# A change to a kernel

A Trainium2 kernel in raw Bass. Each change is traced through the code before it is run; then its result is given, and at the end why.

## The inputs

From the reference program:

~~~python
kernel_name = 'mk_lm_tower_d1_tok_ids1024_r4_bd1f98'
~~~

The reference program's inputs, by name, type and shape:

~~~text
x: int32 [32, 128]
L0_tok_emb0: float32 [5000, 256]
L0_tok_emb1: float32 [5000, 64]
L0_tok_emb2: float32 [40000, 16]
L0_tok_emb3: float32 [217735, 4]
L0_tok_proj0: float32 [256, 256]
L0_tok_proj1: float32 [256, 64]
L0_tok_proj2: float32 [256, 16]
L0_tok_proj3: float32 [256, 4]
L0_attn_W_kqv: float32 [256, 768]
L0_attn_b_kqv: float32 [768]
L0_attn_W_proj: float32 [256, 256]
L0_attn_b_proj: float32 [256]
L0_attn_slopes: float32 [16]
L0_ffn_gate_weight: float32 [32, 256]
L0_ffn_gate_up_proj: float32 [32, 384, 256]
L0_ffn_down_proj: float32 [32, 256, 192]
~~~

## The kernel

This version passes the check below. Parts that the changes do not touch are left out, as marked.

~~~python
import concourse.bass as bass
from concourse import mybir
from contextlib import ExitStack
def kernel_body(
    nc: bass.Bass,
    tokens: bass.AP,
    emb0: bass.AP,
    emb1: bass.AP,
    emb2: bass.AP,
    emb3: bass.AP,
    proj0: bass.AP,
    proj1: bass.AP,
    proj2: bass.AP,
    proj3: bass.AP,
    w_kqv: bass.AP,
    b_kqv: bass.AP,
    w_proj: bass.AP,
    b_proj: bass.AP,
    slopes: bass.AP,
    gate_weight: bass.AP,
    gate_up_proj: bass.AP,
    down_proj: bass.AP,
    out: bass.AP,
):
    fp32, bf16, i32 = mybir.dt.float32, mybir.dt.bfloat16, mybir.dt.int32
    ALU = mybir.AluOpType
    ACT = mybir.ActivationFunctionType
    AX = mybir.AxisListType
    P = 128
    NB, S = tokens.shape
    DM = emb0.shape[1]
    KC = DM // P
    NTOK = NB * S
    EMBS = [emb0, emb1, emb2, emb3]
    PROJS = [proj0, proj1, proj2, proj3]
    WIDTHS = [e.shape[1] for e in EMBS]
    STARTS = [sum(WIDTHS[:n]) for n in range(4)]
    FIRST_ID = [sum(e.shape[0] for e in EMBS[:n]) for n in range(4)]
    EW = sum(WIDTHS)
    ER = EW - KC * P
    H = slopes.shape[0]
    D = DM // H
    NC = 4
    HC = H // NC
    PAIRS = P // (2 * D)
    NE, F2, _ = gate_up_proj.shape
    F = F2 // 2
    F1 = F - P
    CAP = 256
    CC = CAP // P
    XW = DM + NE
    NEG = 1e30
    BIG = float(1 << 24)
    EPS = 1e-5
    QSCALE = -float(D) ** -0.5
    def head_of(c, j):
        return (j // 2) * 2 * PAIRS + 2 * c + j % 2
    xrow = nc.dram_tensor("xrow", (NTOK + CAP, XW), fp32).ap()
    counts_dram = nc.dram_tensor("counts_dram", (NB, NE, S), bf16).ap()
    ctx = ExitStack()
    with ctx:
        def sb(name, shape, dt=fp32):
            return ctx.enter_context(nc.sbuf_tensor(name, shape, dt))
        def pb(name, shape, dt=fp32):
            return ctx.enter_context(nc.psum_tensor(name, shape, dt))
        def sem(name):
            return ctx.enter_context(nc.semaphore(name))
        ident = sb("ident", [P, P])
        upper_f = sb("upper_f", [P, P])
        upper = sb("upper", [P, P], bf16)
        ones = sb("ones", [P, P], bf16)
        rel_i = sb("rel_i", [P, S], i32)
        rel = sb("rel", [P, S])
        bias_neg = sb("bias_neg", [P, NC, HC, S])
        slopes_b = sb("slopes_b", [P, H])
        slopes_n = sb("slopes_n", [P, H])
        minus_half = sb("minus_half", [P, 1])
        part_i = sb("part_i", [P, 1], i32)
        part_b = sb("part_b", [P, 1], i32)
        even = sb("even", [P, 1])
        odd = sb("odd", [P, 1])
        ids_rows = sb("ids_rows", [NB, S], i32)
        ids_f = sb("ids_f", [NB, S])
# ... lines 84 to 89 left out
        projT_r = sb("projT_r", [ER, DM])
# ... lines 91 to 99 left out
        wkqv = sb("wkqv", [P, KC, 3 * DM])
        wq = sb("wq", [P, KC, DM])
        wproj = sb("wproj", [P, KC, DM])
        zeros = sb("zeros", [P, CC, XW])
# ... lines 104 to 142 left out
        cum_p = sb("cum_p", [NB, NE, S], bf16)
        slot_i = sb("slot_i", [NB, CAP], i32)
        slot_row = sb("slot_row", [NB, CAP])
        seq_i = sb("seq_i", [NB, 1], i32)
        seq_col = sb("seq_col", [NB, 2], bf16)
        slotp_i = sb("slotp_i", [P, CC], i32)
        slotp = sb("slotp", [P, CC])
        spare = sb("spare", [P, CC])
        before = sb("before", [NB, 2, CAP])
        onehot = sb("onehot", [NB, 2, CAP], bf16)
# ... lines 153 to 163 left out
        gu = sb("gu", [P, 2, F2 // P, DM])
        dn = sb("dn", [P, 2, KC, F])
        guT = sb("guT", [P, 2, KC, F2])
# ... lines 167 to 172 left out
        bank = [pb(f"bank{n}", [P, 512]) for n in range(8)]
# ... lines 174 to 179 left out
        yT_ps, ln1T_ps = bank[5][:, 0:DM], bank[5][:, 0:DM]
        proj_ps = bank[6][:, 0:DM]
        logit_ps = bank[6][:, 256:256 + NE]
        cnt_ps = bank[6][0:NE, 384:384 + S]
        y_ps = bank[7][:, 0:H * (D + 1)].rearrange("p (h d) -> p h d", h=H)
        gate_ps, mixed_ps, up_ps = bank[0][:, 0:CAP], bank[1][:, 0:CAP], bank[2][:, 0:CAP]
        eo_ps = bank[3]
        guT_ps = bank[4:6]
        dnT_ps = bank[6]
        xgT_ps = bank[7]
        weights_in = sem("weights_in")
        ids_in = sem("ids_in")
        small_in = sem("small_in")
        pool_const = sem("pool_const")
        pool_step = sem("pool_step")
        ids_float = sem("ids_float")
        setup_T = sem("setup_T")
        dve_step = sem("dve_step")
        ids_ready = sem("ids_ready")
        setup_ready = sem("setup_ready")
        zeros_ready = sem("zeros_ready")
        spare_out = sem("spare_out")
        emb_clear = sem("emb_clear")
        idx_copied = sem("idx_copied")
        gathered = [sem(f"gathered{n}") for n in range(2)]
        embT_done = sem("embT_done")
# ... lines 206 to 252 left out
        cnt_copied = sem("cnt_copied")
        h1_out = [sem(f"h1_out{n}") for n in range(2)]
        row_out = [sem(f"row_out{n}") for n in range(2)]
        cnt_out = [sem(f"cnt_out{n}") for n in range(2)]
        cum_in = sem("cum_in")
        cum_clear = sem("cum_clear")
        p1_left = sem("p1_left")
        before_ready = sem("before_ready")
        onehot_ready = sem("onehot_ready")
        rows_done = sem("rows_done")
        count_ready = sem("count_ready")
        row_a = sem("row_a")
        row_b = sem("row_b")
        row_c = sem("row_c")
        rows_ready = sem("rows_ready")
# ... lines 268 to 270 left out
        gu_in = [sem(f"gu_in{n}") for n in range(2)]
        dn_in = [sem(f"dn_in{n}") for n in range(2)]
        guT_done = sem("guT_done")
        dnT_done = sem("dnT_done")
        wT_copied_act = sem("wT_copied_act")
        wT_copied_dve = sem("wT_copied_dve")
# ... lines 277 to 281 left out
        hT_ready = sem("hT_ready")
        eo_done = sem("eo_done")
        eo_ready = sem("eo_ready")
        added = [sem(f"added{n}") for n in range(2)]
        block = ctx.enter_context(nc.Block())
        AHEAD, BEHIND = 3, 3
        FULL_LO, FULL_HI = BEHIND + 3, NB - AHEAD - 1
        def steps(eng, step):
            for i in range(-AHEAD, FULL_LO):
                step(i, i % 2, lambda lag, i=i: 0 <= i + lag < NB)
            with eng.Fori(FULL_LO // 2, FULL_HI // 2) as t:
                for par in range(2):
                    step(2 * t + par, par, lambda lag: True)
            for i in range(FULL_HI, NB + BEHIND):
                step(i, i % 2, lambda lag, i=i: 0 <= i + lag < NB)
        def known(v):
            return isinstance(v, int)
        def wait(eng, s, v):
            if not known(v) or v > 0:
                eng.wait_ge(s, v)
        @block.sync
        def _(sp):
            sp.dma_start(ids_rows[:], tokens).then_inc(ids_in, 16)
            for n in range(4):
                sp.dma_start(proj_rows[:, :, STARTS[n]:STARTS[n] + WIDTHS[n]],
                             PROJS[n].rearrange("(c p) d -> p c d", p=P)).then_inc(small_in, 16)
            sp.dma_start(gate_rows[:], gate_weight).then_inc(small_in, 16)
            sp.dma_start(bias_rows[:], b_kqv.rearrange("(c p) -> c p", p=P)).then_inc(small_in, 16)
            sp.dma_start(slopes_b[:], slopes.partition_broadcast(P)).then_inc(small_in, 16)
            sp.dma_start(wkqv[:], w_kqv.rearrange("(c p) n -> p c n", p=P)).then_inc(weights_in, 16)
            sp.dma_start(wproj[:], w_proj.rearrange("(c p) n -> p c n", p=P)).then_inc(weights_in, 16)
            sp.dma_start(vbias[:], b_kqv[2 * DM:3 * DM].partition_broadcast(P)).then_inc(weights_in, 16)
            sp.dma_start(pbias[:], b_proj.partition_broadcast(P)).then_inc(weights_in, 16)
            sp.wait_ge(zeros_ready, 1)
            sp.dma_start(xrow[NTOK:NTOK + CAP, :].rearrange("(c p) w -> p c w", p=P), zeros[:]).then_inc(spare_out, 16)
            sp.dma_start(out[NTOK:NTOK + CAP, :].rearrange("(c p) w -> p c w", p=P),
                         zeros[:, :, 0:DM]).then_inc(spare_out, 16)
            def step(i, par, has):
                if has(-3):
                    b, p = i - 3, 1 - par
                    wait(sp, row_ready, b + 1)
                    sp.dma_start(xrow[bass.ds(b * S, S), :], xr[:, p, :]).then_inc(row_out[p], 16)
                if has(-1):
                    b, p = i - 1, 1 - par
                    wait(sp, h1_ready, b + 1)
                    sp.dma_start(out[bass.ds(b * S, S), :], h1[:, p, :]).then_inc(h1_out[p], 16)
                if has(-3):
                    b, p = i - 3, 1 - par
                    wait(sp, cnt_copied, b + 1)
                    sp.dma_start(counts_dram[bass.ds(b, 1), :, :].rearrange("b e s -> e (b s)"),
                                 cnt[:, p, :]).then_inc(cnt_out[p], 16)
            steps(sp, step)
            for n in range(2):
                sp.wait_ge(cnt_out[n], 16 * NB // 2)
            sp.dma_start(cum[:], counts_dram).then_inc(cum_in, 16)
            sp.wait_ge(cum_clear, 1)
            sp.dma_start(cum_p[1:NB, :, :], counts_dram[0:NB - 1, :, :]).then_inc(cum_in, 16)
            def load(e, p, t):
                if not (known(e) and e < 2):
                    wait(sp, guT_done, e - 1)
                    wait(sp, dnT_done, e - 1)
                rows = gate_up_proj[bass.ds(e, 1), :, :].rearrange("e (a f) h -> f (e a) h", a=2)
                sp.dma_start(gu[:, p, 0:3:2, :], rows[0:P, :, :]).then_inc(gu_in[p], 16)
                for a in range(2):
                    sp.dma_start(gu[a * F1:(a + 1) * F1, p, 1, :], rows[P:F, a, :]).then_inc(gu_in[p], 16)
                sp.dma_start(dn[:, p, :, :], down_proj[bass.ds(e, 1), :, :].rearrange("e (c p) f -> p (e c) f", p=P)
                             ).then_inc(dn_in[p], 16)
            load(0, 0, 0)
            load(1, 1, 0)
            with sp.Fori(1, NE // 2) as t:
                for p in range(2):
                    load(2 * t + p, p, t)
            for n in range(2):
                sp.wait_ge(added[n], 16 * CC * NE // 2)
        @block.gpsimd
        def _(pool):
# ... lines 358 to 364 left out
            nc.gpsimd.iota(slotp_i[:], pattern=[[P, CC]], base=0, channel_multiplier=1)
            pool.wait_ge(pool_step, 2)
            nc.gpsimd.affine_select(out=ident[:], in_=ident[:], compare_op=ALU.not_equal, fill=1.0, base=0,
                                    pattern=[[-1, P]], channel_multiplier=1)
            nc.gpsimd.affine_select(out=upper_f[:], in_=upper_f[:], compare_op=ALU.is_ge, fill=0.0, base=0,
                                    pattern=[[1, P]], channel_multiplier=-1).then_inc(pool_const, 1)
            def prepare_gather(b, p, t):
                wait(pool, embT_done, b - 1)
                wait(pool, gathered[p], 64 * t)
                nc.gpsimd.tensor_copy(idx[:, p, :], ids_all[:, bass.ds(b, 1), :].rearrange("p b n -> p (b n)")
                                      ).then_inc(idx_copied, 1)
                nc.gpsimd.memset(emb[:, p, :], 0.0).then_inc(emb_clear, 1)
                wait(pool, emb_clear, b + 1)
                wait(pool, idx_copied, b + 1)
            def gather(p):
                for n in range(4):
                    nc.gpsimd.indirect_dma_start(
                        out=emb[:, p, STARTS[n]:STARTS[n] + WIDTHS[n]], out_offset=None, in_=EMBS[n],
                        in_offset=bass.IndirectOffsetOnAxis(ap=idx[:, p, n:n + 1], axis=0),
                        bounds_check=EMBS[n].shape[0] - 1, oob_is_err=False).then_inc(gathered[p], 16)
            def step(i, par, has, t):
                if has(3):
                    prepare_gather(i + 3, 1 - par, t(3))
                if has(0):
                    b, p = i, par
                    wait(pool, h_copied, b + 1)
                    wait(pool, h1_ready, b - 1)
                    nc.gpsimd.tensor_tensor(hb[:, p, :], h_all[:, bass.ds(b, 1), :].rearrange("p b n -> p (b n)"),
                                            pbias[:], ALU.add).then_inc(hb_ready, 1)
                if has(3):
                    gather(1 - par)
                if has(2):
                    b, p = i + 2, par
                    wait(pool, var1_ready, b + 1)
                    nc.gpsimd.tensor_tensor(rs1[:, p, :], ve1[:, p, :], minus_half[:], ALU.pow).then_inc(rs1_ready, 1)
                if has(-1):
                    b, p = i - 1, 1 - par
                    wait(pool, var2_ready, b + 1)
                    nc.gpsimd.tensor_tensor(rs2[:, p, :], ve2[:, p, :], minus_half[:], ALU.pow).then_inc(rs2_ready, 1)
            pool.wait_ge(ids_ready, 1)
            pool.wait_ge(weights_in, 64)
            for i in range(-AHEAD, FULL_LO):
                step(i, i % 2, lambda lag, i=i: 0 <= i + lag < NB, lambda lag, i=i: (i + lag) // 2)
            with pool.Fori(FULL_LO // 2, FULL_HI // 2) as t:
                for par in range(2):
                    step(2 * t + par, par, lambda lag: True, lambda lag: t + (par + lag) // 2)
            for i in range(FULL_HI, NB + BEHIND):
                step(i, i % 2, lambda lag, i=i: 0 <= i + lag < NB, lambda lag, i=i: (i + lag) // 2)
            pool.wait_ge(spare_out, 32)
            for n in range(2):
                pool.wait_ge(row_out[n], 16 * NB // 2)
                pool.wait_ge(h1_out[n], 16 * NB // 2)
            def fetch(e, p, t):
                wait(pool, rows_ready, e + 1)
                wait(pool, xg_in[p], 16 * CC * t)
                wait(pool, xgT_done, e - 1)
                wait(pool, wcol_ready, e - 1)
                nc.gpsimd.tensor_copy(gidx[:, p, :], rows_all[:, bass.ds(e, 1), :].rearrange("p e c -> p (e c)")
                                      ).then_inc(gidx_copied, 1)
                pool.wait_ge(spare_out, 32)
                wait(pool, gidx_copied, e + 1)
                for c in range(CC):
                    nc.gpsimd.indirect_dma_start(
# ... lines 428 to 457 left out
        def _(act):
            def exps(i, p, c):
                wait(act, min_ready, NC * i + c + 1)
                for j in range(HC):
                    last = nc.scalar.activation(sc[:, p, c, j, :], sc[:, p, c, j, :], ACT.Exp,
                                                bias=mn[:, p, c, j:j + 1], scale=-1.0)
                last.then_inc(prob_ready, 1)
            def probT_copy(i, c):
                wait(act, probT_done, NC * i + c + 1)
                wait(act, pv_done, NC * i + c - 1)
                nc.scalar.copy(pT[:, c % 2, :, :], probT_ps[c % 2][:].rearrange("p (j s) -> p j s", j=HC)
                               ).then_inc(probT_copied, 1)
            def step(i, par, has):
                if has(2):
                    b, p = i + 2, par
                    wait(act, embT_done, b + 1)
                    nc.scalar.copy(embT[:, p, 0:KC * P], embT_ps[:, 0:KC * P])
                    nc.scalar.copy(embT[0:ER, p, KC * P:], embT_ps[0:ER, KC * P:(KC + 1) * P]).then_inc(embT_copied, 1)
                if has(0):
                    exps(i, par, 0)
                if has(-3):
                    b, p = i - 3, 1 - par
                    wait(act, nmax_ready, b + 1)
                    nc.scalar.activation(ex[:, p, :], logits[:, p, :], ACT.Exp, bias=nmax[:, p, :]).then_inc(ex_ready, 1)
                if has(2):
                    b = i + 2
                    wait(act, h_done, b + 1)
                    nc.scalar.copy(h_all[:, bass.ds(b, 1), :].rearrange("p b n -> p (b n)"), h_ps).then_inc(h_copied, 1)
                if has(0):
                    exps(i, par, 1)
                if has(1):
                    b, p = i + 1, 1 - par
                    wait(act, ln1T_done, b + 1)
                    nc.scalar.copy(ln1T[:, p, :], ln1T_ps).then_inc(ln1T_copied, 1)
                if has(0):
                    probT_copy(i, 0)
                if has(-1):
                    b, p = i - 1, 1 - par
                    wait(act, yT_done, b + 1)
                    nc.scalar.copy(yT[:, p, :], yT_ps).then_inc(yT_copied, 1)
                if has(0):
                    exps(i, par, 2)
                    probT_copy(i, 1)
                    exps(i, par, 3)
                    probT_copy(i, 2)
                if has(-2):
                    b, p = i - 2, par
                    wait(act, ln2T_done, b + 1)
                    nc.scalar.copy(ln2T[:, p, :], ln2T_ps).then_inc(ln2T_copied, 1)
                if has(0):
                    probT_copy(i, 3)
            steps(act, step)
            def weights(e, p):
                wait(act, guT_done, e + 1)
                nc.scalar.copy(guT[:, p, 0, :], guT_ps[0][:, 0:F2])
                wait(act, dnT_done, e + 1)
                nc.scalar.copy(dnT[:, p, 0, :], dnT_ps[:, 0:DM])
                nc.scalar.copy(dnT[0:F1, p, 1, :], dnT_ps[0:F1, DM:2 * DM]).then_inc(wT_copied_act, 1)
                wait(act, xgT_done, e + 1)
                nc.scalar.copy(xgT[:, p, :, :], xgT_ps[:].rearrange("p (c s) -> p c s", c=KC)).then_inc(xgT_copied, 1)
            def silus(e):
                wait(act, gate_done, 3 * e + 2)
                wait(act, hT_ready, e)
                nc.scalar.activation(silu_a[:], gate_ps, ACT.Silu)
                nc.scalar.activation(silu_b[:], mixed_ps[0:F1, :], ACT.Silu).then_inc(silu_ready, 1)
            weights(0, 0)
            silus(0)
# ... lines 525 to 534 left out
        def _(dve):
            v = nc.vector
            chain = [0]
            def link(ins):
                chain[0] += 1
                ins.then_inc(dve_step, 1)
                dve.wait_ge(dve_step, chain[0])
            v.memset(zeros[:], 0.0).then_inc(zeros_ready, 1)
            v.memset(ones[:], 1.0)
            v.memset(seen[:, 1, :], 0.0)
            v.memset(vv[:, :, :, D:D + 1], 1.0)
            v.memset(cum_p[:], 0.0).then_inc(cum_clear, 1)
            dve.wait_ge(ids_in, 16)
            v.tensor_copy(ids_f[:], ids_rows[:]).then_inc(ids_float, 1)
            dve.wait_ge(pool_const, 1)
            v.tensor_copy(upper[:], upper_f[:])
            v.tensor_copy(rel[:], rel_i[:])
            v.tensor_copy(slot_row[:], slot_i[:])
            v.memset(seq_col[:, 1:2], 1.0)
            v.tensor_copy(seq_col[:, 0:1], seq_i[:])
            v.tensor_copy(slotp[:], slotp_i[:])
            v.tensor_scalar(spare[:], slotp_i[:], float(NTOK - P), None, ALU.add)
            link(v.tensor_scalar(part_b[:], part_i[:], D, None, ALU.bitwise_and))
            link(v.tensor_scalar(even[:], part_b[:], 0.0, None, ALU.is_equal))
            v.tensor_scalar(odd[:], even[:], -1.0, 1.0, ALU.mult, ALU.add)
            dve.wait_ge(setup_T, 1)
            link(v.tensor_copy(ids_t[:], bank[3][:, 0:NB]))
            for n in range(4):
                v.tensor_scalar(low[:, n, :], ids_t[:], float(FIRST_ID[n]), BIG, ALU.is_lt, ALU.mult)
                last = v.tensor_scalar(shifted[:, n, :], ids_t[:], -float(FIRST_ID[n]), None, ALU.add)
            link(last)
            v.tensor_tensor(ids_all[:].rearrange("p b n -> p n b"), low[:], shifted[:], ALU.add).then_inc(ids_ready, 1)
            dve.wait_ge(setup_T, 2)
            v.tensor_copy(projT[:], bank[0][:].rearrange("p (c n) -> p c n", c=KC))
            v.tensor_copy(projT_r[:], bank[1][0:ER, 0:DM])
            v.tensor_copy(gateT[:], bank[2][:, 0:KC * NE].rearrange("p (c n) -> p c n", c=KC))
            link(v.tensor_copy(bias_t[:], bank[2][:, 128:128 + 3 * KC]))
            v.tensor_scalar(qbias[:], bias_t[:, KC:2 * KC], QSCALE, None, ALU.mult)
            v.tensor_scalar(kbias_even[:], bias_t[:, 0:KC], even[:], None, ALU.mult)
            v.tensor_scalar(kbias_odd[:], bias_t[:, 0:KC], odd[:], None, ALU.mult)
            dve.wait_ge(weights_in, 64)
            v.tensor_scalar(wq[:], wkqv[:, :, DM:2 * DM], QSCALE, None, ALU.mult)
            link(v.tensor_scalar(slopes_n[:], slopes_b[:], -1.0, None, ALU.mult))
            for c in range(NC):
                for j in range(HC):
                    n = head_of(c, j)
                    last = v.tensor_scalar(bias_neg[:, c, j, :], rel[:], slopes_n[:, n:n + 1], None, ALU.mult)
            link(last)
            link(v.tensor_scalar(rel[:], rel[:], 0.0, NEG, ALU.is_gt, ALU.mult))
            for c in range(NC):
                for j in range(HC):
                    last = v.tensor_tensor(bias_neg[:, c, j, :], bias_neg[:, c, j, :], rel[:], ALU.add)
            last.then_inc(setup_ready, 1)
            dve.wait_ge(setup_ready, 1)
            def scores(i, p, c):
                n = NC * i + c
                wait(dve, score_done, n + 1)
                if c == 0:
                    wait(dve, pv_done, NC * (i - 1))
                v.tensor_tensor(sc[:, p, c, :, :], score_ps[c % 2][:].rearrange("p (j s) -> p j s", j=HC),
                                bias_neg[:, c, :, :], ALU.add).then_inc(score_read, 1)
                wait(dve, score_read, n + 1)
                v.tensor_reduce(mn[:, p, c, :], sc[:, p, c, :, :], axis=AX.X, op=ALU.min).then_inc(min_ready, 1)
            def variance(st, mv, ve, b, mv_done, var_ready):
                v.bn_aggr(mv, st).then_inc(mv_done, 1)
                wait(dve, mv_done, b + 1)
                v.tensor_scalar(ve, mv[:, 1:2], EPS, None, ALU.add).then_inc(var_ready, 1)
            def step(i, par, has, t):
                if has(0):
                    scores(i, par, 0)
                    wait(dve, v_done, i + 1)
                    wait(dve, pv_done, NC * (i - 1))
                    v.tensor_tensor(vv[:, par, :, 0:D], v_ps.rearrange("p (h d) -> p h d", h=H),
                                    vbias[:].rearrange("p (h d) -> p h d", h=H), ALU.add).then_inc(v_ready, 1)
                if has(-3):
                    b, p = i - 3, 1 - par
# ... lines 611 to 685 left out
                if has(-3):
                    b, p = i - 3, 1 - par
                    wait(dve, cnt_done, b + 1)
                    wait(dve, cnt_out[p], 16 * t(-3))
                    v.tensor_scalar(cnt[:, p, :], cnt_ps, float(CAP), None, ALU.min).then_inc(cnt_copied, 1)
                if has(-1):
                    b, p = i - 1, 1 - par
                    wait(dve, rs2_ready, b + 1)
                    wait(dve, row_out[p], 16 * t(-1))
                    v.tensor_scalar(xr[:, p, 0:DM], h1[:, p, :], mv2[:, p, 0:1], rs2[:, p, :],
                                    ALU.subtract, ALU.mult).then_inc(ln2_ready, 1)
            for i in range(-AHEAD, FULL_LO):
                step(i, i % 2, lambda lag, i=i: 0 <= i + lag < NB, lambda lag, i=i: (i + lag) // 2)
            with dve.Fori(FULL_LO // 2, FULL_HI // 2) as t:
                for par in range(2):
                    step(2 * t + par, par, lambda lag: True, lambda lag: t + (par + lag) // 2)
            for i in range(FULL_HI, NB + BEHIND):
                step(i, i % 2, lambda lag, i=i: 0 <= i + lag < NB, lambda lag, i=i: (i + lag) // 2)
            dve.wait_ge(cum_in, 32)
            def spread(e, p):
                wait(dve, onehot_ready, e - 1)
                v.tensor_scalar(before[:, p, :], slot_row[:], cum_p[:, bass.ds(e, 1), S - 1:S].rearrange("b e s -> b (e s)"),
                                None, ALU.is_lt).then_inc(before_ready, 1)
                wait(dve, before_ready, e + 1)
                wait(dve, rows_done, e - 1)
                v.scalar_tensor_tensor(onehot[:, p, :], slot_row[:],
                                       cum[:, bass.ds(e, 1), S - 1:S].rearrange("b e s -> b (e s)"),
                                       before[:, p, :], ALU.is_lt, ALU.subtract).then_inc(onehot_ready, 1)
            cumrow_ps = eo_ps[:, 0:CC * S].rearrange("p (c s) -> p c s", c=CC)
            base_ps = eo_ps[:, CC * S:CC * S + 2 * CC].rearrange("p (c k) -> p c k", c=CC)
            def number(e, p):
                wait(dve, rows_done, e + 1)
                for c in range(CC):
                    v.tensor_scalar(le[:, p, c, :], cumrow_ps[:, c, :], slotp[:, c:c + 1], None, ALU.is_le, ALU.add,
                                    accum_out=nle[:, p, c:c + 1])
                v.tensor_tensor(t_a[:, p, :], base_ps[:, :, 1], spare[:], ALU.mult).then_inc(row_a, 1)
                wait(dve, row_a, e + 1)
                v.tensor_tensor(t_b[:, p, :], spare[:], t_a[:, p, :], ALU.subtract).then_inc(row_b, 1)
                v.tensor_tensor(t_c[:, p, :], base_ps[:, :, 0], nle[:, p, :], ALU.add).then_inc(row_c, 1)
                wait(dve, row_b, e + 1)
                wait(dve, row_c, e + 1)
                v.tensor_tensor(rows_all[:, bass.ds(e, 1), :].rearrange("p e c -> p (e c)"), t_b[:, p, :], t_c[:, p, :],
                                ALU.add).then_inc(rows_ready, 1)
            def weights(e, p):
                wait(dve, guT_done, e + 1)
                v.tensor_copy(guT[:, p, 1, :], guT_ps[1][:, 0:F2]).then_inc(wT_copied_dve, 1)
            def take_weights(e, p, t):
                wait(dve, xg_in[p], 16 * CC * (t + 1))
                wait(dve, eo_ready, e - 1)
                v.tensor_copy(wcol[:, p, :], xg[:, p, :, bass.ds(e + DM, 1)].rearrange("p c o -> p (c o)")
                              ).then_inc(wcol_ready, 1)
            def gates(e):
                wait(dve, silu_ready, e + 1)
                wait(dve, gate_done, 3 * e + 3)
                wait(dve, eo_done, e)
                v.tensor_tensor(hT_a[:], silu_a[:], up_ps, ALU.mult)
                v.tensor_tensor(hT_b[:], silu_b[:], mixed_ps[F1:P, :], ALU.mult).then_inc(hT_ready, 1)
            def weigh(e, p, t):
                wait(dve, eo_done, e + 1)
                wait(dve, wcol_ready, e + 1)
                wait(dve, added[p], 16 * CC * t)
                for c in range(CC):
                    last = v.tensor_scalar(eo[:, p, c, :], eo_ps[:, c * DM:(c + 1) * DM], wcol[:, p, c:c + 1], None,
                                           ALU.mult)
                last.then_inc(eo_ready, 1)
            spread(0, 0)
            number(0, 0)
            spread(1, 1)
            number(1, 1)
            weights(0, 0)
            take_weights(0, 0, 0)
            def expert(e, p, t, ids, more):
                if ids:
                    spread(e + 2, p)
                gates(e)
                if ids:
                    number(e + 2, p)
                if more:
                    weights(e + 1, 1 - p)
                    take_weights(e + 1, 1 - p, t + p)
                weigh(e, p, t)
# ... lines 767 to 774 left out
        def _(pe):
            mm, tr = nc.tensor.matmul, nc.tensor.transpose
            pe.wait_ge(pool_const, 1)
            pe.wait_ge(ids_float, 1)
            tr(bank[3][:, 0:NB], ids_f[:], ident[0:NB, 0:NB]).then_inc(setup_T, 1)
            pe.wait_ge(small_in, 16 * 7)
            for c in range(KC):
                for r in range(KC):
                    tr(bank[0][:, c * DM + r * P:c * DM + (r + 1) * P], proj_rows[:, r, c * P:(c + 1) * P], ident[:])
            for r in range(KC):
                tr(bank[1][0:ER, r * P:(r + 1) * P], proj_rows[:, r, KC * P:EW], ident[:])
                tr(bank[2][:, r * NE:(r + 1) * NE], gate_rows[:, r * P:(r + 1) * P], ident[0:NE, 0:NE])
            tr(bank[2][:, 128:128 + 3 * KC], bias_rows[:], ident[0:3 * KC, 0:3 * KC]).then_inc(setup_T, 1)
            pe.wait_ge(setup_ready, 1)
            def transposed(dst, src, done):
                for c in range(KC):
                    last = tr(dst[:, c * P:(c + 1) * P], src[:, c * P:(c + 1) * P], ident[:])
                last.then_inc(done, 1)
            def score(i, p, c):
                n = NC * i + c
                if c == 0:
                    wait(pe, qk_ready, i + 1)
                wait(pe, score_read, n - 1)
                if c == 1:
                    wait(pe, v_ready, i + 1)
                rows = slice(2 * D * c, 2 * D * (c + 1))
                for r in range(KC):
                    last = mm(score_ps[c % 2][:, r * 2 * S:(r + 1) * 2 * S], qT[rows, p, r, :],
                              kT[rows, p, r, :, :].rearrange("p a s -> p (a s)"), start=True, stop=True)
                last.then_inc(score_done, 1)
            def probT(i, p, c):
                n = NC * i + c
                wait(pe, prob_ready, n + 1)
                wait(pe, probT_copied, n - 1)
                for j in range(HC):
                    last = tr(probT_ps[c % 2][:, j * S:(j + 1) * S], sc[:, p, c, j, :], ident[:])
                last.then_inc(probT_done, 1)
            def pv(i, p, c):
                if c == 0:
                    wait(pe, v_ready, i + 1)
                    wait(pe, y_ready, i)
                wait(pe, probT_copied, NC * i + c + 1)
                for j in range(HC):
                    n = head_of(c, j)
                    last = mm(y_ps[:, n, :], pT[:, c % 2, j, :], vv[:, p, n, :], start=True, stop=True)
                last.then_inc(pv_done, 1)
            def qk(i, par, n, w):
                b, p = i + 1, 1 - par
                if n == 0:
                    wait(pe, ln1T_copied, b + 1)
                    wait(pe, score_read, NC * b - 1)
                for r in range(KC):
                    o = (n * KC + r) * S
                    for c in range(KC):
                        last = mm(bank[0][:, o:o + S], w[:, c, r * P:(r + 1) * P],
                                  ln1T[:, p, c * P:(c + 1) * P], start=(c == 0), stop=(c == KC - 1))
                if n == 1:
                    last.then_inc(qk_done, 1)
            def step(i, par, has, t):
# ... lines 834 to 903 left out
                if has(-3):
                    b, p = i - 3, 1 - par
                    wait(pe, seen_ready, b + 1)
                    wait(pe, cnt_copied, b)
                    wait(pe, logit_copied, b + 1)
                    wait(pe, h1_ready, min(b + 3, NB) if known(b) else b + 3)
                    mm(cnt_ps, mask[:, p, :], upper[:], start=True, stop=False)
                    mm(cnt_ps, seen[:, 1 - p, :], ones[:], start=False, stop=True).then_inc(cnt_done, 1)
                if has(-2):
                    b, p = i - 2, par
                    wait(pe, ln2T_copied, b + 1)
                    wait(pe, logit_copied, b)
                    wait(pe, cnt_copied, b - 1)
                    wait(pe, h1_ready, min(b + 2, NB) if known(b) else b + 2)
                    for c in range(KC):
                        last = mm(logit_ps, ln2T[:, p, c * P:(c + 1) * P], gateT[:, c, :], start=(c == 0), stop=(c == KC - 1))
                    last.then_inc(logit_done, 1)
            for i in range(-AHEAD, FULL_LO):
                step(i, i % 2, lambda lag, i=i: 0 <= i + lag < NB, lambda lag, i=i: (i + lag) // 2)
            with pe.Fori(FULL_LO // 2, FULL_HI // 2) as t:
                for par in range(2):
                    step(2 * t + par, par, lambda lag: True, lambda lag: t + (par + lag) // 2)
            for i in range(FULL_HI, NB + BEHIND):
                step(i, i % 2, lambda lag, i=i: 0 <= i + lag < NB, lambda lag, i=i: (i + lag) // 2)
            pe.wait_ge(cnt_copied, NB)
            pe.wait_ge(cum_in, 32)
            def rows(e, p):
                wait(pe, onehot_ready, e + 1)
                wait(pe, rows_ready, e)
                wait(pe, eo_ready, e - 2)
                for c in range(CC):
                    mm(eo_ps[:, c * S:(c + 1) * S], onehot[:, p, c * P:(c + 1) * P],
                       cum[:, bass.ds(e, 1), :].rearrange("b e s -> b (e s)"), start=True, stop=True)
                for c in range(CC):
                    o = CC * S + 2 * c
                    last = mm(eo_ps[:, o:o + 2], onehot[:, p, c * P:(c + 1) * P], seq_col[:], start=True, stop=True)
                last.then_inc(rows_done, 1)
            def weightsT(e, p, t):
                wait(pe, gu_in[p], 48 * (t + 1))
                wait(pe, wT_copied_act, e)
                wait(pe, wT_copied_dve, e)
                for c in range(KC):
                    for m in range(F2 // P):
                        last = tr(guT_ps[c][:, m * P:(m + 1) * P], gu[:, p, m, c * P:(c + 1) * P], ident[:])
                last.then_inc(guT_done, 1)
                wait(pe, dn_in[p], 16 * (t + 1))
                for c in range(KC):
                    tr(dnT_ps[:, c * P:(c + 1) * P], dn[:, p, c, 0:P], ident[:])
                    last = tr(dnT_ps[0:F1, DM + c * P:DM + (c + 1) * P], dn[:, p, c, P:F], ident[:])
                last.then_inc(dnT_done, 1)
            def tokensT(e, p, t):
                wait(pe, xg_in[p], 16 * CC * (t + 1))
                for k in range(KC):
                    for c in range(CC):
                        last = tr(xgT_ps[:, k * CAP + c * P:k * CAP + (c + 1) * P], xg[:, p, c, k * P:(k + 1) * P], ident[:])
                last.then_inc(xgT_done, 1)
            def gate_up(e, p):
                wait(pe, wT_copied_act, e + 1)
                wait(pe, wT_copied_dve, e + 1)
                wait(pe, xgT_copied, e + 1)
                for m, dst in enumerate((gate_ps, mixed_ps, up_ps)):
                    for k in range(KC):
                        last = mm(dst, guT[:, p, k, m * P:(m + 1) * P], xgT[:, p, k, :], start=(k == 0), stop=(k == KC - 1))
                    last.then_inc(gate_done, 1)
            def down(e, p):
                wait(pe, hT_ready, e + 1)
                wait(pe, eo_ready, e)
                wait(pe, rows_ready, min(e + 3, NE) if known(e) else e + 3)
                for c in range(CC):
                    cs = slice(c * P, (c + 1) * P)
                    o = eo_ps[:, c * DM:(c + 1) * DM]
                    mm(o, hT_a[:, cs], dnT[:, p, 0, :], start=True, stop=False)
                    last = mm(o, hT_b[:, cs], dnT[0:F1, p, 1, :], start=False, stop=True)
                last.then_inc(eo_done, 1)
            rows(0, 0)
            rows(1, 1)
            weightsT(0, 0, 0)
            tokensT(0, 0, 0)
            def expert(e, p, t, ids, more):
                gate_up(e, p)
                if ids:
                    rows(e + 2, p)
                if more:
                    weightsT(e + 1, 1 - p, t + p)
                    tokensT(e + 1, 1 - p, t + p)
                down(e, p)
            for p in range(2):
                expert(p, p, 0, True, True)
            with pe.Fori(1, NE // 2 - 1) as t:
                for p in range(2):
# ... lines 994 to 996 left out
_INS = ['x', 'L0_tok_emb0', 'L0_tok_emb1', 'L0_tok_emb2', 'L0_tok_emb3', 'L0_tok_proj0', 'L0_tok_proj1', 'L0_tok_proj2',
        'L0_tok_proj3', 'L0_attn_W_kqv', 'L0_attn_b_kqv', 'L0_attn_W_proj', 'L0_attn_b_proj', 'L0_attn_slopes',
        'L0_ffn_gate_weight', 'L0_ffn_gate_up_proj', 'L0_ffn_down_proj']
_SPARE = 256
def kernel(**inputs):
# ... lines 1002 to 1007 left out
    for name in _INS:
        a = _np.ascontiguousarray(inputs[name])
        arrays[f"in_{name}_dram"] = a
        args.append(nc.dram_tensor(f"in_{name}_dram", a.shape, _mybir.dt.from_np(a.dtype), kind="ExternalInput").ap())
    nb, s = inputs['x'].shape
    dm = inputs['L0_tok_emb0'].shape[1]
    args.append(nc.dram_tensor("out_0_dram", (nb * s + _SPARE, dm), _mybir.dt.float32, kind="ExternalOutput").ap())
# ... lines 1015 to 1018 left out
~~~

## The check

Each version is built for the chip and then run in the instruction-level simulator with its race detector on. The run must end, and the outputs must be finite and agree with the reference within bounds. A version can fail by a data race, a semaphore race, a deadlock, NaN or inf, wrong values, a read of memory that it has not written, or a refusal by the build. The simulator fills memory that was never written with NaN and refuses most reads of bytes that still belong to an earlier tile. The race detector takes semaphore waits and drains, with what follows from them, as order. Queue order serves between TensorE's matmuls and transposes, except in the row-tile case below; on another engine it does not order a compute instruction's write after an earlier compute instruction's read, whatever the distance. It also counts as data races, when nothing orders them, two engines on one PSUM bank and 32-partition quadrant, reads included; two matmuls from different row tiles of one tiling mode into one bank and quadrant; and two Pool instructions in which different Q7 cores both read or both write the same 16 partitions, the cores being counted from each operand's start partition. A wait on an engine's compute instruction covers its earlier compute instructions. Most reads of SBUF or PSUM bytes last written under another tensor's name are refused, padding included.

## Change 1, to the kernel above

~~~diff
--- before.py
+++ after.py
@@ -71,6 +71,7 @@
         ones = sb("ones", [P, P], bf16)
         rel_i = sb("rel_i", [P, S], i32)
         rel = sb("rel", [P, S])
+        later = sb("later", [P, S])
         bias_neg = sb("bias_neg", [P, NC, HC, S])
         slopes_b = sb("slopes_b", [P, H])
         slopes_n = sb("slopes_n", [P, H])
@@ -183,6 +184,8 @@
         cnt_ps = bank[6][0:NE, 384:384 + S]
         y_ps = bank[7][:, 0:H * (D + 1)].rearrange("p (h d) -> p h d", h=H)
         gate_ps, mixed_ps, up_ps = bank[0][:, 0:CAP], bank[1][:, 0:CAP], bank[2][:, 0:CAP]
+        cumrow_ps = bank[2][:, CAP:CAP + CC * S].rearrange("p (c s) -> p c s", c=CC)
+        base_ps = bank[1][:, CAP:CAP + 2 * CC].rearrange("p (c k) -> p c k", c=CC)
         eo_ps = bank[3]
         guT_ps = bank[4:6]
         dnT_ps = bank[6]
@@ -196,6 +199,7 @@
         setup_T = sem("setup_T")
         dve_step = sem("dve_step")
         ids_ready = sem("ids_ready")
+        proj_ready = sem("proj_ready")
         setup_ready = sem("setup_ready")
         zeros_ready = sem("zeros_ready")
         spare_out = sem("spare_out")
@@ -256,7 +260,7 @@
         cnt_out = [sem(f"cnt_out{n}") for n in range(2)]
         cum_in = sem("cum_in")
         cum_clear = sem("cum_clear")
-        p1_left = sem("p1_left")
+        slots_ready = sem("slots_ready")
         before_ready = sem("before_ready")
         onehot_ready = sem("onehot_ready")
         rows_done = sem("rows_done")
@@ -316,6 +320,18 @@
             sp.dma_start(xrow[NTOK:NTOK + CAP, :].rearrange("(c p) w -> p c w", p=P), zeros[:]).then_inc(spare_out, 16)
             sp.dma_start(out[NTOK:NTOK + CAP, :].rearrange("(c p) w -> p c w", p=P),
                          zeros[:, :, 0:DM]).then_inc(spare_out, 16)
+            def load(e, p, t):
+                if not (known(e) and e < 2):
+                    wait(sp, guT_done, e - 1)
+                    wait(sp, dnT_done, e - 1)
+                rows = gate_up_proj[bass.ds(e, 1), :, :].rearrange("e (a f) h -> f (e a) h", a=2)
+                sp.dma_start(gu[:, p, 0:3:2, :], rows[0:P, :, :]).then_inc(gu_in[p], 16)
+                for a in range(2):
+                    sp.dma_start(gu[a * F1:(a + 1) * F1, p, 1, :], rows[P:F, a, :]).then_inc(gu_in[p], 16)
+                sp.dma_start(dn[:, p, :, :], down_proj[bass.ds(e, 1), :, :].rearrange("e (c p) f -> p (e c) f", p=P)
+                             ).then_inc(dn_in[p], 16)
+            load(0, 0, 0)
+            load(1, 1, 0)
             def step(i, par, has):
                 if has(-3):
                     b, p = i - 3, 1 - par
@@ -334,20 +350,7 @@
             for n in range(2):
                 sp.wait_ge(cnt_out[n], 16 * NB // 2)
             sp.dma_start(cum[:], counts_dram).then_inc(cum_in, 16)
-            sp.wait_ge(cum_clear, 1)
             sp.dma_start(cum_p[1:NB, :, :], counts_dram[0:NB - 1, :, :]).then_inc(cum_in, 16)
-            def load(e, p, t):
-                if not (known(e) and e < 2):
-                    wait(sp, guT_done, e - 1)
-                    wait(sp, dnT_done, e - 1)
-                rows = gate_up_proj[bass.ds(e, 1), :, :].rearrange("e (a f) h -> f (e a) h", a=2)
-                sp.dma_start(gu[:, p, 0:3:2, :], rows[0:P, :, :]).then_inc(gu_in[p], 16)
-                for a in range(2):
-                    sp.dma_start(gu[a * F1:(a + 1) * F1, p, 1, :], rows[P:F, a, :]).then_inc(gu_in[p], 16)
-                sp.dma_start(dn[:, p, :, :], down_proj[bass.ds(e, 1), :, :].rearrange("e (c p) f -> p (e c) f", p=P)
-                             ).then_inc(dn_in[p], 16)
-            load(0, 0, 0)
-            load(1, 1, 0)
             with sp.Fori(1, NE // 2) as t:
                 for p in range(2):
                     load(2 * t + p, p, t)
@@ -402,8 +405,9 @@
                     wait(pool, var2_ready, b + 1)
                     nc.gpsimd.tensor_tensor(rs2[:, p, :], ve2[:, p, :], minus_half[:], ALU.pow).then_inc(rs2_ready, 1)
             pool.wait_ge(ids_ready, 1)
-            pool.wait_ge(weights_in, 64)
             for i in range(-AHEAD, FULL_LO):
+                if i == 0:
+                    pool.wait_ge(weights_in, 64)
                 step(i, i % 2, lambda lag, i=i: 0 <= i + lag < NB, lambda lag, i=i: (i + lag) // 2)
             with pool.Fori(FULL_LO // 2, FULL_HI // 2) as t:
                 for par in range(2):
@@ -506,6 +510,8 @@
                     nc.scalar.copy(ln2T[:, p, :], ln2T_ps).then_inc(ln2T_copied, 1)
                 if has(0):
                     probT_copy(i, 3)
+            act.wait_ge(zeros_ready, 1)
+            nc.scalar.copy(cum_p[0:1, :, :], zeros[0:1, 0, 0:S].unsqueeze(1).to_broadcast([1, NE, S])).then_inc(cum_clear, 1)
             steps(act, step)
             def weights(e, p):
                 wait(act, guT_done, e + 1)
@@ -539,24 +545,15 @@
                 chain[0] += 1
                 ins.then_inc(dve_step, 1)
                 dve.wait_ge(dve_step, chain[0])
+            dve.wait_ge(ids_in, 16)
+            v.tensor_copy(ids_f[:], ids_rows[:]).then_inc(ids_float, 1)
             v.memset(zeros[:], 0.0).then_inc(zeros_ready, 1)
             v.memset(ones[:], 1.0)
             v.memset(seen[:, 1, :], 0.0)
             v.memset(vv[:, :, :, D:D + 1], 1.0)
-            v.memset(cum_p[:], 0.0).then_inc(cum_clear, 1)
-            dve.wait_ge(ids_in, 16)
-            v.tensor_copy(ids_f[:], ids_rows[:]).then_inc(ids_float, 1)
             dve.wait_ge(pool_const, 1)
             v.tensor_copy(upper[:], upper_f[:])
-            v.tensor_copy(rel[:], rel_i[:])
-            v.tensor_copy(slot_row[:], slot_i[:])
-            v.memset(seq_col[:, 1:2], 1.0)
-            v.tensor_copy(seq_col[:, 0:1], seq_i[:])
-            v.tensor_copy(slotp[:], slotp_i[:])
-            v.tensor_scalar(spare[:], slotp_i[:], float(NTOK - P), None, ALU.add)
-            link(v.tensor_scalar(part_b[:], part_i[:], D, None, ALU.bitwise_and))
-            link(v.tensor_scalar(even[:], part_b[:], 0.0, None, ALU.is_equal))
-            v.tensor_scalar(odd[:], even[:], -1.0, 1.0, ALU.mult, ALU.add)
+            link(v.tensor_copy(rel[:], rel_i[:]))
             dve.wait_ge(setup_T, 1)
             link(v.tensor_copy(ids_t[:], bank[3][:, 0:NB]))
             for n in range(4):
@@ -564,27 +561,26 @@
                 last = v.tensor_scalar(shifted[:, n, :], ids_t[:], -float(FIRST_ID[n]), None, ALU.add)
             link(last)
             v.tensor_tensor(ids_all[:].rearrange("p b n -> p n b"), low[:], shifted[:], ALU.add).then_inc(ids_ready, 1)
+            v.tensor_scalar(later[:], rel[:], 0.0, NEG, ALU.is_gt, ALU.mult)
+            link(v.tensor_scalar(part_b[:], part_i[:], D, None, ALU.bitwise_and))
+            link(v.tensor_scalar(even[:], part_b[:], 0.0, None, ALU.is_equal))
+            v.tensor_scalar(odd[:], even[:], -1.0, 1.0, ALU.mult, ALU.add)
+            dve.wait_ge(small_in, 16 * 7)
+            link(v.tensor_scalar(slopes_n[:], slopes_b[:], -1.0, None, ALU.mult))
             dve.wait_ge(setup_T, 2)
             v.tensor_copy(projT[:], bank[0][:].rearrange("p (c n) -> p c n", c=KC))
-            v.tensor_copy(projT_r[:], bank[1][0:ER, 0:DM])
+            v.tensor_copy(projT_r[:], bank[1][0:ER, 0:DM]).then_inc(proj_ready, 1)
             v.tensor_copy(gateT[:], bank[2][:, 0:KC * NE].rearrange("p (c n) -> p c n", c=KC))
             link(v.tensor_copy(bias_t[:], bank[2][:, 128:128 + 3 * KC]))
             v.tensor_scalar(qbias[:], bias_t[:, KC:2 * KC], QSCALE, None, ALU.mult)
             v.tensor_scalar(kbias_even[:], bias_t[:, 0:KC], even[:], None, ALU.mult)
             v.tensor_scalar(kbias_odd[:], bias_t[:, 0:KC], odd[:], None, ALU.mult)
-            dve.wait_ge(weights_in, 64)
-            v.tensor_scalar(wq[:], wkqv[:, :, DM:2 * DM], QSCALE, None, ALU.mult)
-            link(v.tensor_scalar(slopes_n[:], slopes_b[:], -1.0, None, ALU.mult))
             for c in range(NC):
                 for j in range(HC):
                     n = head_of(c, j)
-                    last = v.tensor_scalar(bias_neg[:, c, j, :], rel[:], slopes_n[:, n:n + 1], None, ALU.mult)
-            link(last)
-            link(v.tensor_scalar(rel[:], rel[:], 0.0, NEG, ALU.is_gt, ALU.mult))
-            for c in range(NC):
-                for j in range(HC):
-                    last = v.tensor_tensor(bias_neg[:, c, j, :], bias_neg[:, c, j, :], rel[:], ALU.add)
-            last.then_inc(setup_ready, 1)
+                    v.scalar_tensor_tensor(bias_neg[:, c, j, :], rel[:], slopes_n[:, n:n + 1], later[:], ALU.mult, ALU.add)
+            dve.wait_ge(weights_in, 64)
+            v.tensor_scalar(wq[:], wkqv[:, :, DM:2 * DM], QSCALE, None, ALU.mult).then_inc(setup_ready, 1)
             dve.wait_ge(setup_ready, 1)
             def scores(i, p, c):
                 n = NC * i + c
@@ -701,6 +697,16 @@
                     step(2 * t + par, par, lambda lag: True, lambda lag: t + (par + lag) // 2)
             for i in range(FULL_HI, NB + BEHIND):
                 step(i, i % 2, lambda lag, i=i: 0 <= i + lag < NB, lambda lag, i=i: (i + lag) // 2)
+            def weights(e, p):
+                wait(dve, guT_done, e + 1)
+                v.tensor_copy(guT[:, p, 1, :], guT_ps[1][:, 0:F2]).then_inc(wT_copied_dve, 1)
+            v.tensor_copy(slot_row[:], slot_i[:])
+            v.memset(seq_col[:, 1:2], 1.0)
+            v.tensor_copy(seq_col[:, 0:1], seq_i[:])
+            v.tensor_copy(slotp[:], slotp_i[:])
+            v.tensor_scalar(spare[:], slotp_i[:], float(NTOK - P), None, ALU.add).then_inc(slots_ready, 1)
+            dve.wait_ge(slots_ready, 1)
+            weights(0, 0)
             dve.wait_ge(cum_in, 32)
             def spread(e, p):
                 wait(dve, onehot_ready, e - 1)
@@ -711,8 +717,6 @@
                 v.scalar_tensor_tensor(onehot[:, p, :], slot_row[:],
                                        cum[:, bass.ds(e, 1), S - 1:S].rearrange("b e s -> b (e s)"),
                                        before[:, p, :], ALU.is_lt, ALU.subtract).then_inc(onehot_ready, 1)
-            cumrow_ps = eo_ps[:, 0:CC * S].rearrange("p (c s) -> p c s", c=CC)
-            base_ps = eo_ps[:, CC * S:CC * S + 2 * CC].rearrange("p (c k) -> p c k", c=CC)
             def number(e, p):
                 wait(dve, rows_done, e + 1)
                 for c in range(CC):
@@ -726,9 +730,6 @@
                 wait(dve, row_c, e + 1)
                 v.tensor_tensor(rows_all[:, bass.ds(e, 1), :].rearrange("p e c -> p (e c)"), t_b[:, p, :], t_c[:, p, :],
                                 ALU.add).then_inc(rows_ready, 1)
-            def weights(e, p):
-                wait(dve, guT_done, e + 1)
-                v.tensor_copy(guT[:, p, 1, :], guT_ps[1][:, 0:F2]).then_inc(wT_copied_dve, 1)
             def take_weights(e, p, t):
                 wait(dve, xg_in[p], 16 * CC * (t + 1))
                 wait(dve, eo_ready, e - 1)
@@ -752,7 +753,6 @@
             number(0, 0)
             spread(1, 1)
             number(1, 1)
-            weights(0, 0)
             take_weights(0, 0, 0)
             def expert(e, p, t, ids, more):
                 if ids:
@@ -785,7 +785,7 @@
                 tr(bank[1][0:ER, r * P:(r + 1) * P], proj_rows[:, r, KC * P:EW], ident[:])
                 tr(bank[2][:, r * NE:(r + 1) * NE], gate_rows[:, r * P:(r + 1) * P], ident[0:NE, 0:NE])
             tr(bank[2][:, 128:128 + 3 * KC], bias_rows[:], ident[0:3 * KC, 0:3 * KC]).then_inc(setup_T, 1)
-            pe.wait_ge(setup_ready, 1)
+            pe.wait_ge(proj_ready, 1)
             def transposed(dst, src, done):
                 for c in range(KC):
                     last = tr(dst[:, c * P:(c + 1) * P], src[:, c * P:(c + 1) * P], ident[:])
@@ -919,24 +919,23 @@
                         last = mm(logit_ps, ln2T[:, p, c * P:(c + 1) * P], gateT[:, c, :], start=(c == 0), stop=(c == KC - 1))
                     last.then_inc(logit_done, 1)
             for i in range(-AHEAD, FULL_LO):
+                if i == -1:
+                    pe.wait_ge(setup_ready, 1)
                 step(i, i % 2, lambda lag, i=i: 0 <= i + lag < NB, lambda lag, i=i: (i + lag) // 2)
             with pe.Fori(FULL_LO // 2, FULL_HI // 2) as t:
                 for par in range(2):
                     step(2 * t + par, par, lambda lag: True, lambda lag: t + (par + lag) // 2)
             for i in range(FULL_HI, NB + BEHIND):
                 step(i, i % 2, lambda lag, i=i: 0 <= i + lag < NB, lambda lag, i=i: (i + lag) // 2)
-            pe.wait_ge(cnt_copied, NB)
-            pe.wait_ge(cum_in, 32)
             def rows(e, p):
                 wait(pe, onehot_ready, e + 1)
                 wait(pe, rows_ready, e)
-                wait(pe, eo_ready, e - 2)
+                wait(pe, hT_ready, e - 1)
                 for c in range(CC):
-                    mm(eo_ps[:, c * S:(c + 1) * S], onehot[:, p, c * P:(c + 1) * P],
+                    mm(cumrow_ps[:, c, :], onehot[:, p, c * P:(c + 1) * P],
                        cum[:, bass.ds(e, 1), :].rearrange("b e s -> b (e s)"), start=True, stop=True)
                 for c in range(CC):
-                    o = CC * S + 2 * c
-                    last = mm(eo_ps[:, o:o + 2], onehot[:, p, c * P:(c + 1) * P], seq_col[:], start=True, stop=True)
+                    last = mm(base_ps[:, c, :], onehot[:, p, c * P:(c + 1) * P], seq_col[:], start=True, stop=True)
                 last.then_inc(rows_done, 1)
             def weightsT(e, p, t):
                 wait(pe, gu_in[p], 48 * (t + 1))
@@ -961,6 +960,8 @@
                 wait(pe, wT_copied_act, e + 1)
                 wait(pe, wT_copied_dve, e + 1)
                 wait(pe, xgT_copied, e + 1)
+                wait(pe, hT_ready, e)
+                wait(pe, rows_ready, min(e + 2, NE) if known(e) else e + 2)
                 for m, dst in enumerate((gate_ps, mixed_ps, up_ps)):
                     for k in range(KC):
                         last = mm(dst, guT[:, p, k, m * P:(m + 1) * P], xgT[:, p, k, :], start=(k == 0), stop=(k == KC - 1))
@@ -968,23 +969,24 @@
             def down(e, p):
                 wait(pe, hT_ready, e + 1)
                 wait(pe, eo_ready, e)
-                wait(pe, rows_ready, min(e + 3, NE) if known(e) else e + 3)
                 for c in range(CC):
                     cs = slice(c * P, (c + 1) * P)
                     o = eo_ps[:, c * DM:(c + 1) * DM]
                     mm(o, hT_a[:, cs], dnT[:, p, 0, :], start=True, stop=False)
                     last = mm(o, hT_b[:, cs], dnT[0:F1, p, 1, :], start=False, stop=True)
                 last.then_inc(eo_done, 1)
+            weightsT(0, 0, 0)
+            pe.wait_ge(cum_in, 32)
             rows(0, 0)
             rows(1, 1)
-            weightsT(0, 0, 0)
             tokensT(0, 0, 0)
             def expert(e, p, t, ids, more):
                 gate_up(e, p)
+                if more:
+                    weightsT(e + 1, 1 - p, t + p)
                 if ids:
                     rows(e + 2, p)
                 if more:
-                    weightsT(e + 1, 1 - p, t + p)
                     tokensT(e + 1, 1 - p, t + p)
                 down(e, p)
             for p in range(2):
~~~

### Trace

1. Hunks, in order.
   - New SBUF `later`.
   - `cumrow_ps` moves to bank 2 columns 256 on, and `base_ps` to bank 1 columns 256 on; both were in `eo_ps` (bank 3).
   - Semaphores: `proj_ready` is new, and `p1_left` becomes `slots_ready`.
   - SP: `load(0)` and `load(1)` go ahead of the steps, and the `cum_clear` wait goes.
   - Pool: the `weights_in` wait moves to i == 0.
   - ACT: `cum_p` row 0 is copied from `zeros`.
   - DVE setup is reordered, `bias_neg` is built with one `scalar_tensor_tensor`, the slot constants move after the steps, and `weights(0, 0)` moves ahead of the `cum_in` wait.
   - PE: the setup wait splits into `proj_ready` and, at i == -1, `setup_ready`. `pe.wait_ge(cnt_copied, NB)` goes. `rows` waits on `hT_ready`, `gate_up` gains two waits, `down` loses one. `weightsT(0, 0, 0)` goes ahead of the `cum_in` wait, and in `expert` it goes ahead of `rows`.

2. Space and `later`. It adds S fp32 per partition, 512 bytes at S = 128. The omitted allocations prevent a total, and the growth is small. `later` is written from `rel` after `link(v.tensor_copy(rel...))`. Its reader comes after several later `link` waits, and a wait on an engine's compute instruction covers its earlier compute instructions. `slopes_n` is linked too, after `small_in` at 16 * 7 (four proj loads, gate, bias, slopes: seven). Closed.

3. Is `later` arithmetically the old mask? The old form is rel * slopes_n + (rel > 0) * NEG, and the new one is (rel * slopes_n) + later. They match.

4. `cum_p` row 0: does DVE read it in order with the ACT write? ACT waits `zeros_ready` and writes partition 0, broadcasting S zeros over NE; the SP DMA writes partitions 1 to NB-1, which is disjoint. No engine waits on `cum_clear` now. ACT's copy precedes its step instructions, and for instance `ex_ready`, `probT_copied` and `ln1T_copied` are incremented after it. PE waits `probT_copied`, then increments `pv_done`, which DVE awaits in `scores`. So the copy is covered before `spread` reads. Closed.

5. Early loads: `gu` and `dn` are separate tensors with no earlier reader, and the later `load(2)` still waits `guT_done` and `dnT_done` at 1. Counts stay 48 and 16 per trip. Closed.

6. Pool wait: `pbias` is first used under `has(0)`, that is at i = 0, and the wait is just ahead of it. `ids_ready` still guards `idx`. Closed.

7. PE start: can a step at i = -3 or -2 write a bank that DVE is still reading for `gateT` or `bias_t` (bank 2, after `proj_ready`)? The bank names for `embT_ps`, `h_ps` and `v_ps` are in omitted lines, so this stays undecided. Visible `qk` writes bank 0 at i = -1, after `setup_ready`. `projT` and `projT_r` are covered by `proj_ready`.

8. Slot constants: `spare` increments `slots_ready`, DVE waits for 1, and this covers `slot_row`, `seq_col` and `slotp`. PE reads `seq_col` in `rows(0)` after `onehot_ready` at 1, which DVE increments later. Closed.

9. Banks 1 and 2 in the expert phase. `rows(e+2)` writes them inside expert e, after `gate_up(e)`. DVE reads `up_ps` (bank 2) and `mixed_ps` (bank 1) in `gates(e)`, and ACT reads `mixed_ps` for `silu_b`. `wait(pe, hT_ready, e - 1)` with e+2 gives hT_ready ≥ e+1, so `gates(e)` is finished, and it waited on `silu_ready`. In the other direction, `number(e+2)` reads both banks, and `gate_up(e+1)` waits `rows_ready` at e+3, which is after `number(e+2)`. For e = 0 it waits 2, after `number(1)`; for the last expert `min` caps it at NE. The matmul groups of `gate_up` close before `rows` issues, so no open group loses its has_written bits. Closed.

10. Deadlock over the new waits? Expert 0: `gate_up(0)` needs `rows_ready` 2, which the DVE prologue gives. `weightsT(1)` needs `wT_copied_act` and `wT_copied_dve` at 1, given by `weights(0)` on both engines. `rows(2)` needs `hT_ready` 1, from `gates(0)`, which is ahead of `number(2)` on DVE. DVE's `weights(0, 0)` before `cum_in` needs `guT_done` 1, and PE issues that before its own `cum_in` wait. No cycle. `eo_ps` no longer shares bank 3 with `rows`; `down` waits `eo_ready` at e. Closed.

11. `weightsT(0, 0, 0)` now follows the steps directly. Its waits are `wait(pe, gu_in[p], 48)`, then `wT_copied_act` and `wT_copied_dve` at 0, which the helper skips, and later `dn_in[p]` at 16. The loads were issued before any step. None of these waits refers to the end of phase 1.

12. What does phase 1 still hold? `dnT_ps` is bank 6, and so is `cnt_ps = bank[6][0:NE, 384:384 + S]`. PE's last step is i = NB + 2, where only lag -3 is in range, with b = NB-1. It issues the `cnt_ps` matmuls with `then_inc(cnt_done, 1)`; the `has(-2)` block after it is false. DVE then does `wait(dve, cnt_done, b + 1)` and `wait(dve, cnt_out[p], ...)`, and reads `cnt_ps` in `v.tensor_scalar(cnt[:, p, :], cnt_ps, ...)`, incrementing `cnt_copied` to NB.

13. Does anything order PE's `tr(dnT_ps...)` after that read? The old `pe.wait_ge(cnt_copied, NB)` did. `cum_in` at 32 would as well, through `cnt_out`, but it now stands after `weightsT(0, 0, 0)`. The `cnt_copied` wait inside the last step asks only for b = NB-1, the previous batch. Omitted PE step lines lie ahead of the `cnt_ps` matmul, so they cannot wait for a read that follows its completion. The transposes into banks 4 and 5 take time but wait on nothing from DVE.

14. Overlap: `dnT_ps[:, c * P:...]` covers partitions 0 to 127 of bank 6, and `dnT_ps[0:F1, DM + c * P:...]` reaches the columns of `cnt_ps` if DM is 256. Either way bank 6, quadrant 0 has a TensorE write and a VectorE read with no order between them. The Trainium skill's PSUM page says to guard by bank and quadrant, since two engines there together collide even at disjoint columns. If the overwrite came first, the last counts would also be wrong.

15. Weighing: steps 12 to 14 give an unordered pair resting on printed lines and present on every schedule as far as semaphores go. It comes before any wrong value could reach an output. Step 7 is only possible. The other moves close. The forecast is a data race on bank 6 between DVE's last `cnt_ps` read and PE's `dnT_ps` transposes of expert 0.

Verdict before the run: it fails with a data race (chance of passing: 5 in 100).

### Result

The version failed with a data race.

~~~text
PsumBankConflict: PSUM bank conflict (core 0): DVE READ(bank6) and the earlier PE WRITE(bank6) both use PSUM bank 6, partitions 0-31, and nothing orders them: the earlier instruction is PE instruction #2196 and engine DVE is only synchronized with PE instructions through #2186.
Prior Instruction I-4186 :  PE Matmult out=[dt.float32@bank6_set+384:[[512, 64], [1, 128]]] in=[dt.float32@ident_set:[[128, 128], [1, 128]], dt.float32@dn_set+320:[[768, 128], [1, 64]]] start_tensor_calc=True stop_tensor_calc=True is_transpose=True tile_size=(128, 64) tile_position=(0, 0)  update:S[dnT_done]++1
Current Instruction I-2509 : DVE TensorScalarPtr wait:S[cnt_out1]>=240 out=[dt.bfloat16@cnt_set+128:[[256, 32], [1, 128]]] in=[dt.float32@bank6_set+384:[[512, 32], [1, 128]], 256] op0=AluOpType.min reverse0=False op1=AluOpType.bypass reverse1=False apply_transpose=False is_tensor_scalar_addr=False is_scalar_tensor_tensor=False is_tensor_tensor_scan=False negate_second_output=False  update:S[cnt_copied]++1
  Fil
~~~

## Trying a fix

Step 13 found this fault. PE #2196 is the tenth transpose of weightsT(0, 0, 0), six guT and four dnT; DVE, synchronized through #2186, reads cnt_ps at column 384 of bank 6. The removed wait for cnt_copied at NB must stand before weightsT.

~~~diff
--- before.py
+++ after.py
@@ -976,4 +976,5 @@
                     last = mm(o, hT_b[:, cs], dnT[0:F1, p, 1, :], start=False, stop=True)
                 last.then_inc(eo_done, 1)
+            pe.wait_ge(cnt_copied, NB)
             weightsT(0, 0, 0)
             pe.wait_ge(cum_in, 32)
~~~

The NB-th cnt_copied increment follows DVE's last cnt_ps read, so every dnT_ps transpose comes after it. That read needs only cnt_done and cnt_out, both served without weightsT(0, 0, 0), so no cycle forms; DVE's weights(0, 0) comes later. The transposes still precede the cum_in wait. The remaining risk is a fault in left-out lines or in the moved rows banks, hidden because the first run stopped before rows(0); the printed waits there close. Chance of passing: 90 in 100.

The patched version passed the check.

The pass confirms that the restored `pe.wait_ge(cnt_copied, NB)` closes the reported race and that no second fault lay behind it in the simulator; the patched version was not run on a chip. The patch cures the fault. It gives up overlap of the six `guT` transposes with the last `cnt_ps` read. Inside `weightsT`, ahead of the `dnT_ps` transposes, is another place for expert 0, but banks 4 and 5 then rest on left-out lines.

## Why change 1 failed

The Trainium skill's PSUM page decides the case: accesses by two engines to one bank and quadrant must be ordered. In the first kernel both `pe.wait_ge(cnt_copied, NB)` and the `cum_in` wait stood before all expert work on PE. By that page a chip is harmed as well: an overlap raises `PSUM_COLLISION`, and an earlier overwrite gives wrong counts (not run).

The trace in hindsight. The forecast was right. Steps 12 to 14 decided it: they named the bank, the removed wait, the moved `cum_in` wait and the DVE and PE lines. Step 14's condition "if DM is 256" is settled by the message, since `+384` is DM + 128. Step 7 rested on left-out lines; the patched version keeps the `proj_ready` start and differs from the failing one only by the restored wait, so the simulator found no conflict there. The closings of steps 4, 9 and 10 are likewise consistent with that pass.

To carry over. When a phase-end wait is removed and work is moved ahead of the next wait, list each PSUM bank and quadrant that the moved work reads or writes, and find what orders it after the last read or write there by another engine.
